# A change to a kernel

A Trainium2 kernel in Tile for eight cores. Each change is traced through the code before it is run; then its result is given, and at the end why.

## The inputs

From the reference program:

~~~python
kernel_name = 'mk_prb_d1_jaxref_r4_7a048c'
~~~

The reference program's inputs, by name, type and shape, before any split over the cores:

~~~text
L0_attn_x: bfloat16 [16, 512, 256]
L0_attn_w_down_q: bfloat16 [128, 256]
L0_attn_w_down_kv: bfloat16 [128, 256]
L0_attn_w_up_q: bfloat16 [1024, 128]
L0_attn_w_up_k: bfloat16 [1024, 128]
L0_attn_w_up_v: bfloat16 [1024, 128]
L0_attn_w_out: bfloat16 [256, 1024]
L0_attn_ln_scale: bfloat16 [256]
L0_attn_ln_bias: bfloat16 [256]
L0_ffn_centroids: bfloat16 [8, 256]
L0_ffn_ln_g: bfloat16 [256]
L0_ffn_ln_b: bfloat16 [256]
L0_ffn_w1: bfloat16 [8, 256, 1024]
L0_ffn_b1: bfloat16 [8, 1024]
L0_ffn_w2: bfloat16 [8, 1024, 256]
L0_ffn_b2: bfloat16 [8, 256]
~~~

## The kernel

This version passes the check below.

~~~python
from contextlib import nullcontext
import numpy as np
from statistics import NormalDist
import concourse.bass as bass
import concourse.tile as tile
from concourse import mybir
from concourse.kernels.custom_comms.mesh import tile_mesh_allgather_device
from concourse.replica_groups import get_cc_xor_peer_info
AF = mybir.ActivationFunctionType
ALU = mybir.AluOpType
AX = mybir.AxisListType
F32 = mybir.dt.float32
F16 = mybir.dt.float16
BF = mybir.dt.bfloat16
I32 = mybir.dt.int32
EPS = 1e-5
GROUPS = [list(range(8))]
SHARD = ("core_a", "core_b", "hbm")
T, E, C = 8192, 8, 1024
OFF = 14
STEPS = 2
FFN_AT = 11
OP0_AT = 12
def input_shard_spec():
    return {
        "L0_attn_x": (SHARD, None, None),
        "L0_ffn_w1": (SHARD, None, None),
        "L0_ffn_b1": (SHARD, None),
        "L0_ffn_w2": (SHARD, None, None),
        "L0_ffn_b2": (SHARD, None),
    }
def _consts():
    f = 1.0 / 10000.0 ** (np.arange(0, 64, 2, dtype=np.float32) / 64)
    f = np.concatenate([f, f])[::2]
    col = np.arange(512)
    ang = np.outer(f, ((col % 128) * 4 + col // 128).astype(np.float32))
    cos = np.concatenate([np.cos(ang)] * 4, 0).astype(np.float16)
    s = np.sin(ang)
    sin = np.concatenate([-s, s, -s, s], 0).astype(np.float16)
    nd = NormalDist()
    cf = np.zeros((128, 64), np.float32)
    for e in range(7):
        q = 1 / (8 - e)
        z = nd.inv_cdf(1 - q)
        cf[:, e] = z
        cf[:, 8 + e] = 1 / ((T - C * e) * nd.pdf(z))
        cf[:, 16 + e] = OFF * cf[:, 8 + e]
    for e in range(8):
        cf[:, 24 + e] = C * e - 1
    p = np.arange(128)
    for i in range(8):
        cf[:, 32 + i] = p * 8 + i
    cf[:, 40] = 8 * p
    iota = np.zeros((8, 128), np.float16)
    for i in range(8):
        iota[i] = p * 8 + i
    iota = np.broadcast_to(iota.reshape(1, 1024), (128, 1024)).astype(np.float16)
    tri = np.triu(np.ones((128, 128), np.float32), 1)
    ident = np.eye(128, dtype=np.float32)
    ones = np.ones((128, 128), np.float32)
    f32c = np.concatenate([cf, ident, tri, ones], 1)
    sel = np.zeros((128, 2, 128), np.float16)
    for j in range(2):
        sel[j, j] = 1
        sel[64 + j, j] = 1
    f16c = np.concatenate([cos, sin, iota, ident.astype(np.float16), sel.reshape(128, 256)], 1).astype(np.float16)
    return f32c, f16c
def kernel(tc: tile.TileContext, ins: dict, outs: list) -> None:
    nc = tc.nc
    V, S, PE, G = nc.vector, nc.scalar, nc.tensor, nc.gpsimd
    out = outs[0]
    f32c, f16c = _consts()
    d_f32 = nc.inline_tensor(f32c, name="cf32")
    d_f16 = nc.inline_tensor(f16c, name="cf16")
    fall = nc.dram_tensor("fall", [T, 256], BF)
    pid = nc.partition_id()
    hall = nc.dram_tensor("hall", [T, 256], F16)
    with tc.sbuf_pool(name="k", bufs=1) as kp, tc.sbuf_pool(name="w", bufs=2) as wp, \
            tc.sbuf_pool(name="st", bufs=3) as st, tc.psum_pool(name="ps", bufs=1) as pp:
        def ex_tile():
            return pp.tile([128, 2, 512], F32, name="ex", tag="ex", bufs=3)
        def mx_tile(dt=F32, n=512):
            if dt == F32:
                return pp.tile([128, 512], F32, name="mx", tag="av", bufs=1)[:, 0:n]
            return pp.tile([128, 2, 1024], dt, name="mx", tag="ex", bufs=3)[:, 0, 0:n]
        def rt_tile(n, dt=F32):
            return pp.tile([128, n], dt, name="rt", tag="rt", bufs=1)
        xt = kp.tile([128, 8, 256], BF, name="xt")
        xin = ins["L0_attn_x"].rearrange("b (p q) d -> b p q d", q=4)
        nc.sync.dma_start(out=xt[:, 0:4, :], in_=xin[0])
        nc.scalar.dma_start(out=xt[:, 4:8, :], in_=xin[1])
        rows = kp.tile([32, 128], BF, name="rows")
        def row_load(r0_, r1_, nm, pat):
            nc.sync.dma_start(out=rows[r0_:r1_, :], in_=ins["L0_" + nm].rearrange(pat, p=128))
        cf = kp.tile([128, 448], F32, name="cf")
        nc.sync.dma_start(out=cf[:], in_=d_f32[:, :])
        ch = kp.tile([128, 2048 + 128 + 256], F16, name="ch")
        row_load(0, 2, "attn_ln_scale", "(c p) -> c p")
        row_load(2, 4, "attn_ln_bias", "(c p) -> c p")
        row_load(4, 6, "ffn_ln_g", "(c p) -> c p")
        row_load(6, 8, "ffn_ln_b", "(c p) -> c p")
        row_load(8, 16, "ffn_b1", "o (c p) -> (o c) p")
        row_load(16, 32, "ffn_centroids", "e (c p) -> (e c) p")
        nc.scalar.dma_start(out=ch[:], in_=d_f16[:, :])
        wnat = kp.tile([128, 2, 256], BF, name="wnat")
        nc.sync.dma_start(out=wnat[:, 0, :], in_=ins["L0_attn_w_down_q"][:, :])
        nc.sync.dma_start(out=wnat[:, 1, :], in_=ins["L0_attn_w_down_kv"][:, :])
        early = kp.tile([128, 8192], BF, name="early", tag="big")
        unat = early[:, 0:3072].rearrange("p (k a j) -> p k a j", k=3, a=8)
        onat = early[:, 3072:5120].rearrange("p (a j) -> p a j", a=2)
        xT = early[:, 5120:7168].rearrange("p (c t) -> p c t", c=2)
        for k, n in enumerate(("q", "k", "v")):
            nc.sync.dma_start(out=unat[:, k], in_=ins["L0_attn_w_up_" + n].rearrange("(a p) j -> p a j", p=128))
        nc.sync.dma_start(out=onat, in_=ins["L0_attn_w_out"].rearrange("(a p) j -> p a j", p=128))
        w1 = kp.tile([128, 2, 1024], BF, name="w1")
        w2 = kp.tile([128, 8, 256], BF, name="w2")
        b2 = kp.tile([128, 256], BF, name="b2")
        def ffn_loads():
            nc.sync.dma_start(out=w1[:], in_=ins["L0_ffn_w1"].rearrange("o (c p) f -> p (o c) f", p=128))
            nc.sync.dma_start(out=w2[:], in_=ins["L0_ffn_w2"].rearrange("o (c p) f -> p (o c) f", p=128))
            nc.sync.dma_start(out=b2[:], in_=ins["L0_ffn_b2"][:, :].to_broadcast([128, 256]))
        zc, invc, tgc, ebc, iotar, pcol = (cf[:, 0:7], cf[:, 8:15], cf[:, 16:23], cf[:, 24:32], cf[:, 32:40], cf[:, 40:41])
        ident32, tri, ones32 = cf[:, 64:192], cf[:, 192:320], cf[:, 320:448]
        cosT, sinT, iota16 = ch[:, 0:512], ch[:, 512:1024], ch[:, 1024:2048]
        ident16 = ch[:, 2048:2176]
        sel16 = ch[:, 2176:2432].rearrange("p (j m) -> p j m", j=2)
        identb = kp.tile([128, 128], BF, name="identb")
        V.tensor_copy(out=identb[:], in_=ident32)
        onesb = kp.tile([128, 128], BF, name="onesb")
        V.memset(onesb[:], 1.0)
        avgb = kp.tile([128, 128], BF, name="avgb")
        G.memset(avgb[:], 1.0 / 128.0)
        warm = kp.tile([128, 1], F32, name="warm")
        V.memset(warm[:], 1.0)
        S.activation(out=warm[:], in_=warm[:], func=AF.Sqrt)
        mv = kp.tile([128, 8, 2], F32, name="mv")
        rr = kp.tile([128, 2, 8], F32, name="rr")
        hat = kp.tile([128, 8, 256], F16, name="hat", tag="hat")
        hT = kp.tile([128, 2, 1024], F16, name="hT")
        pc = kp.tile([128, 32], F32, name="pc")
        mcol = mv[:, :, 0:1].rearrange("p i o -> p (i o)")
        r0 = rr[:, 0, :]
        r1 = rr[:, 1, :]
        def norm_tokens(b):
            ts = slice(4 * b, 4 * b + 4)
            for i in range(4 * b, 4 * b + 4):
                bs = st.tile([128, 6], F32, name="bs")
                V.bn_stats(out=bs[:], in_=xt[:, i, :])
                V.bn_aggr(out=mv[:, i, :], in_=bs[:])
            vcol = mv[:, ts, 1:2].rearrange("p i o -> p (i o)")
            V.tensor_scalar(out=rr[:, 0, ts], in0=vcol, scalar1=1.0 + EPS, scalar2=EPS * EPS, op0=ALU.mult, op1=ALU.add)
            V.tensor_scalar(out=rr[:, 1, ts], in0=vcol, scalar1=EPS, scalar2=None, op0=ALU.add)
            S.activation(out=rr[:, :, ts], in_=rr[:, :, ts], func=AF.Sqrt)
            V.reciprocal(rr[:, :, ts], rr[:, :, ts])
            for i in range(4 * b, 4 * b + 4):
                V.tensor_scalar(out=hat[:, i, :], in0=xt[:, i, :], scalar1=mv[:, i, 0:1], scalar2=r0[:, i:i + 1], op0=ALU.subtract, op1=ALU.mult)
        def norm_transposes(b):
            tp = pp.tile([128, 2, 1024], F16, name="mx", tag="ex", bufs=3)
            for c in range(2):
                for i in range(4):
                    PE.transpose(tp[:, c, i * 128:(i + 1) * 128], hat[:, 4 * b + i, c * 128:(c + 1) * 128], ident16)
                dst = hT[:, c, b * 512:(b + 1) * 512]
                if c == 0:
                    S.activation(out=dst, in_=tp[:, c, 0:512], func=AF.Identity, scale=pc[:, c:c + 1], bias=pc[:, 2 + c:3 + c])
                else:
                    V.tensor_scalar(out=dst, in0=tp[:, c, 0:512], scalar1=pc[:, c:c + 1], scalar2=pc[:, 2 + c:3 + c], op0=ALU.mult, op1=ALU.add)
        norm_tokens(0)
        pc_ps = rt_tile(32, BF)
        PE.transpose(pc_ps[:], rows[:], identb[0:32, 0:32])
        V.tensor_copy(out=pc[:], in_=pc_ps[:])
        wdT = kp.tile([128, 2, 2, 128], BF, name="wdT")
        tp = mx_tile(BF, 512)
        for k in range(2):
            for c in range(2):
                PE.transpose(tp[:, (2 * k + c) * 128:(2 * k + c + 1) * 128], wnat[:, k, c * 128:(c + 1) * 128], identb[:])
        S.copy(out=wdT[:].rearrange("p a b c -> p (a b c)"), in_=tp[:])
        norm_transposes(0)
        wuT = kp.tile([128, 3, 1024], BF, name="wuT")
        def wu_unit(k):
            tp = mx_tile(BF, 1024)
            for a in range(8):
                PE.transpose(tp[:, a * 128:(a + 1) * 128], unat[:, k, a, :], identb[:])
            if k == 2:
                S.copy(out=wuT[:, k, :], in_=tp[:])
                return
            for eo in range(2):
                dst = wuT[:, k, :].rearrange("p (h o f) -> p o h f", o=2, f=32)[:, eo]
                src = tp[:].rearrange("p (h f o) -> p o h f", o=2, f=32)[:, eo]
                if k == 0:
                    S.activation(out=dst, in_=src, func=AF.Copy, scale=0.125)
                else:
                    V.tensor_copy(out=dst, in_=src)
        wu_unit(0)
        wu_unit(1)
        every = kp.tile([128, 8, 80], F32, name="every")
        def scores():
            gc = kp.tile([128, 2, 8], F32, name="gc")
            for c in range(2):
                V.tensor_scalar(out=gc[:, c, :], in0=pc[:, 16:32].rearrange("p (e c) -> p c e", c=2)[:, c, :],
                                scalar1=pc[:, 4 + c:5 + c], scalar2=None, op0=ALU.mult)
            gb = kp.tile([128, 2, 16], BF, name="gb")
            V.tensor_copy(out=gb[:, :, 0:8], in_=gc[:])
            V.tensor_tensor(out=gb[:, :, 8:16], in0=gc[:], in1=gb[:, :, 0:8], op=ALU.subtract)
            for c in range(2):
                tp = mx_tile(BF, 1024)
                for i in range(8):
                    PE.transpose(tp[:, i * 128:(i + 1) * 128], xt[:, i, c * 128:(c + 1) * 128], identb[:])
                S.copy(out=xT[:, c, :], in_=tp[:])
            sc = rt_tile(144)
            for i in range(8):
                for c in range(2):
                    PE.matmul(sc[:, i * 16:(i + 1) * 16], lhsT=xT[:, c, i * 128:(i + 1) * 128], rhs=gb[:, c, :], start=(c == 0), stop=(c == 1))
            for c in range(2):
                PE.matmul(sc[:, 128:144], lhsT=onesb[:], rhs=gb[:, c, :], start=(c == 0), stop=(c == 1))
            scs = kp.tile([128, 9, 2, 8], F32, name="scs")
            V.tensor_copy(out=scs[:].rearrange("p i h e -> p (i h e)"), in_=sc[:])
            sx = kp.tile([128, 9, 8], F32, name="sx")
            V.tensor_tensor(out=sx[:], in0=scs[:, :, 0, :], in1=scs[:, :, 1, :], op=ALU.add)
            own80 = kp.tile([128, 80], F32, name="own")
            own = own80[:, 0:64].rearrange("p (e i) -> p e i", e=8)
            tmp = kp.tile([128, 8, 8], F32, name="tmp")
            V.tensor_tensor(out=tmp[:], in0=mcol.unsqueeze(1).to_broadcast([128, 8, 8]), in1=sx[:, 8, :].unsqueeze(2).to_broadcast([128, 8, 8]), op=ALU.mult)
            V.tensor_tensor(out=tmp[:], in0=sx[:, 0:8, :].rearrange("p i e -> p e i"), in1=tmp[:], op=ALU.subtract)
            V.tensor_tensor(out=own, in0=tmp[:], in1=r0.unsqueeze(1).to_broadcast([128, 8, 8]), op=ALU.mult)
            V.tensor_tensor(out=tmp[:], in0=own, in1=own, op=ALU.mult)
            V.tensor_reduce(out=own80[:, 64:72], in_=own, axis=AX.X, op=ALU.add)
            V.tensor_reduce(out=own80[:, 72:80], in_=tmp[:], axis=AX.X, op=ALU.add)
            lp = rt_tile(16)
            PE.matmul(lp[:], lhsT=ones32, rhs=own80[:, 64:80], start=True, stop=True)
            ms = kp.tile([128, 16], F32, name="ms")
            V.tensor_scalar(out=ms[:], in0=lp[:], scalar1=1.0 / C, scalar2=None, op0=ALU.mult)
            V.tensor_scalar(out=own80[:, 64:72], in0=ms[:, 0:8], scalar1=1.0 / 8, scalar2=None, op0=ALU.mult)
            V.tensor_tensor(out=ms[:, 0:8], in0=ms[:, 0:8], in1=ms[:, 0:8], op=ALU.mult)
            V.tensor_tensor(out=ms[:, 8:16], in0=ms[:, 8:16], in1=ms[:, 0:8], op=ALU.subtract)
            V.tensor_scalar(out=ms[:, 8:16], in0=ms[:, 8:16], scalar1=1.0 / 64, scalar2=0.0, op0=ALU.mult, op1=ALU.max)
            S.activation(out=own80[:, 72:80], in_=ms[:, 8:16], func=AF.Sqrt)
            S.activation(out=warm[:], in_=own80[:, 72:73], func=AF.Exp, scale=0.0)
            tile_mesh_allgather_device(tc, every[:], own80[:], "R p f -> S p R f", replica_groups=GROUPS)
        woT = kp.tile([128, 8, 256], BF, name="woT")
        base = kp.tile([128, 8, 256], F32, name="base")
        def wo_unit(a):
            tp = mx_tile(BF, 1024)
            for h in range(8):
                PE.transpose(tp[:, h * 128:(h + 1) * 128], onat[:, a, h * 128:(h + 1) * 128], identb[:])
            S.copy(out=woT[:, :, a * 128:(a + 1) * 128], in_=tp[:].rearrange("p (h o) -> p h o", h=8))
        def base_unit(i):
            G.tensor_scalar(out=base[:, i, :], in0=xt[:, i, :], scalar1=rc[:, 0, i:i + 1], scalar2=rc[:, 1, i:i + 1], op0=ALU.mult, op1=ALU.add)
        hg = kp.tile([128, 8, 256], F16, name="hg")
        fT = kp.tile([128, 2, 1024], F16, name="fT")
        gl = kp.tile([128, 8, 1024], F16, name="gl", tag="big")
        fo = kp.tile([128, 8, 256], BF, name="fo")
        fg = kp.tile([128, 8, 256], BF, name="fg", tag="hat")
        def ffn_gather(h):
            for i in range(4 * h, 4 * h + 4):
                G.indirect_dma_start(out=hg[:, i, :], out_offset=None, in_=hall[:, :], in_offset=bass.IndirectOffsetOnAxis(ap=tok[:, i:i + 1], axis=0))
        cur = [(0, 0)]
        late = []
        def flush_late():
            while late:
                late.pop(0)()
        tok = kp.tile([128, 8], I32, name="tok")
        slot = kp.tile([128, 8], I32, name="slot")
        def routing():
            ev = every[:, :, 0:64].rearrange("p r (e i) -> p e r i", e=8)
            rtr = rt_tile(512)
            sg = kp.tile([128, 16], F32, name="sg")
            V.tensor_reduce(out=sg[:], in_=every[:, :, 64:80].rearrange("p r s -> p s r"), axis=AX.X, op=ALU.add)
            t0 = kp.tile([128, 7], F32, name="t0")
            inv = kp.tile([128, 7], F32, name="inv")
            tg = kp.tile([128, 7], F32, name="tg")
            V.tensor_tensor(out=t0[:], in0=zc, in1=sg[:, 8:15], op=ALU.mult)
            V.tensor_tensor(out=t0[:], in0=t0[:], in1=sg[:, 0:7], op=ALU.add)
            V.tensor_tensor(out=inv[:], in0=invc, in1=sg[:, 8:15], op=ALU.mult)
            V.tensor_tensor(out=tg[:], in0=tgc, in1=sg[:, 8:15], op=ALU.mult)
            O = kp.tile([128, 9, 64], F32, name="O")
            V.memset(O[:, 0, :], 0.0)
            V.memset(O[:, 8, :], 1.0)
            pend = []
            last = [None]
            def after():
                return tc.issue_after(last[0]) if last[0] is not None else nullcontext()
            def chain(op):
                last[0] = op.ins
                return op
            def flush():
                for f in pend:
                    f()
                pend.clear()
            def as_ri(ap):
                return ap.rearrange("p (r i) -> p r i", r=8)
            def masked(o_ap, e):
                m = st.tile([128, 64], F32, name="m", bufs=4)
                V.scalar_tensor_tensor(out=as_ri(m[:]), in0=as_ri(o_ap), scalar=-1e30, in1=ev[:, e], op0=ALU.mult, op1=ALU.add)
                return m
            def count(m, t, target, col):
                junk = st.tile([128, 64], F32, name="junk", bufs=4)
                cnt = st.tile([128, 1], F32, name="cnt", bufs=4)
                last[0] = V.tensor_scalar(out=junk[:], in0=m[:], scalar1=t, scalar2=-target / 128.0, op0=ALU.is_ge, op1=ALU.add, accum_out=cnt[:]).ins
                pend.append(lambda: PE.matmul(rtr[:, col:col + 1], lhsT=ones32, rhs=cnt[:], start=True, stop=True))
                return junk
            class StageA:
                def __init__(self, e, o_ap):
                    self.e, self.k = e, 0
                    self.m = masked(o_ap, e)
                    self.t = t0[:, e:e + 1]
                    self.ask()
                def ask(self):
                    count(self.m, self.t, C - OFF, 400 + self.k)
                def step(self):
                    tn = st.tile([128, 1], F32, name="tn", bufs=8)
                    V.scalar_tensor_tensor(out=tn[:], in0=rtr[:, 400 + self.k:401 + self.k], scalar=inv[:, self.e:self.e + 1], in1=self.t, op0=ALU.mult, op1=ALU.add)
                    self.t = tn[:]
                    self.k += 1
                    if self.k < STEPS:
                        self.ask()
                    else:
                        th = st.tile([128, 1], F32, name="that", bufs=4)
                        V.tensor_tensor(out=th[:], in0=self.t, in1=tg[:, self.e:self.e + 1], op=ALU.subtract)
                        self.that = th
            sel = kp.tile([128, 8, 64], F32, name="sel")
            cum = kp.tile([128, 8, 64], F32, name="cum")
            ne = kp.tile([128, 8], F32, name="ne")
            def scan(e):
                V.tensor_tensor(out=sel[:, e, :], in0=O[:, e + 1, :], in1=O[:, e, :], op=ALU.subtract)
                V.tensor_tensor_scan(out=cum[:, e, :], data0=ones32[:, 0:1].to_broadcast([128, 64]), data1=sel[:, e, :], initial=0.0, op0=ALU.mult, op1=ALU.add)
            def at(k, h):
                while cur[0] != (k, h):
                    yield
            a = StageA(0, O[:, 0, :])
            yield from at(3, 3)
            flush()
            yield from at(4, 0)
            a.step()
            yield from at(4, 3)
            flush()
            yield from at(0, 0)
            a.step()
            for e in range(7):
                t = a.t
                m = masked(O[:, e, :], e)
                junk = count(m, t, C, 410)
                yield from at(0, 3)
                flush()
                yield from at(1, 0)
                bm = st.tile([128, 64], F32, name="bm")
                V.scalar_tensor_tensor(out=bm[:], in0=junk[:], scalar=-1e30, in1=m[:], op0=ALU.mult, op1=ALU.add)
                t8 = st.tile([128, 8], F32, name="t8")
                V.max(out=t8[:], in_=bm[:])
                for j in range(3):
                    pend.append(lambda j=j: PE.matmul(rtr[:, j * 128:(j + 1) * 128], lhsT=t8[:, j:j + 1].to_broadcast([128, 128]), rhs=ident32, start=True, stop=True))
                kk = st.tile([128, 1], F32, name="kk")
                V.tensor_scalar(out=kk[:], in0=rtr[:, 410:411], scalar1=2.0, scalar2=385.0, op0=ALU.mult, op1=ALU.add)
                nxt = None
                if e < 6:
                    oa = st.tile([128, 64], F32, name="oa")
                    V.scalar_tensor_tensor(out=oa[:], in0=m[:], scalar=a.that[:], in1=O[:, e, :], op0=ALU.is_ge, op1=ALU.add)
                    nxt = StageA(e + 1, oa[:])
                d3 = st.tile([128, 3], F32, name="d3")
                V.tensor_scalar(out=d3[:], in0=t8[:, 0:3], scalar1=t, scalar2=None, op0=ALU.subtract)
                yield from at(1, 3)
                flush()
                yield from at(2, 0)
                if nxt:
                    nxt.step()
                rk = st.tile([128, 3], F32, name="rk")
                for j in range(3):
                    yield from at(*((2, 1), (2, 3), (3, 1))[j])
                    jk = st.tile([128, 384], F16, name="jk", bufs=1)
                    S.activation(out=jk[:], in_=rtr[:, 0:384], func=AF.Sign, scale=-1.0, bias=t8[:, j:j + 1], accum_out=rk[:, j:j + 1])
                yield from at(3, 3)
                sv = st.tile([128, 1], F32, name="sv")
                eq2 = st.tile([128, 3], F32, name="eq2")
                V.scalar_tensor_tensor(out=eq2[:], in0=rk[:], scalar=kk[:], in1=d3[:], op0=ALU.is_equal, op1=ALU.mult, accum_out=sv[:])
                pend.append(lambda: PE.matmul(rtr[:, 411:412], lhsT=ones32, rhs=sv[:], start=True, stop=True))
                yield from at(4, 1)
                flush()
                yield from at(0, 0)
                thr = st.tile([128, 1], F32, name="thr")
                V.tensor_tensor(out=thr[:], in0=rtr[:, 411:412], in1=t, op=ALU.add)
                V.scalar_tensor_tensor(out=O[:, e + 1, :], in0=m[:], scalar=thr[:], in1=O[:, e, :], op0=ALU.is_ge, op1=ALU.add)
                if nxt:
                    nxt.step()
                    a = nxt
                late.append(lambda e=e: scan(e))
            flush_late()
            scan(7)
            V.tensor_copy(out=ne[:], in_=cum[:, :, 63])
            yield
            yield
            lp = rt_tile(8)
            PE.matmul(lp[:], lhsT=tri, rhs=ne[:], start=True, stop=True)
            yield
            lo = kp.tile([128, 2, 8], F32, name="lo")
            V.tensor_copy(out=lo[:, 0, :], in_=lp[:])
            V.tensor_tensor(out=lo[:, 1, :], in0=lp[:], in1=ne[:], op=ALU.add)
            tab = kp.tile([128, 2, 65], F16, name="tab")
            lod = kp.tile([128, 2], F32, name="lod")
            V.tensor_copy(out=lod[:], in_=lo[:, :, bass.ds(pid, 1)].rearrange("p a o -> p (a o)"))
            V.tensor_scalar(out=tab[:, 0, 0:64], in0=cum[:, bass.ds(pid, 1), :].rearrange("p o c -> p (o c)"), scalar1=lod[:, 0:1], scalar2=None, op0=ALU.add)
            V.tensor_copy(out=tab[:, 0, 64:65], in_=pcol)
            V.tensor_scalar(out=tab[:, 1, :], in0=tab[:, 0, :], scalar1=-1.0, scalar2=None, op0=ALU.mult)
            gq = kp.tile([128, 2, 1024], F16, name="gq")
            for a in range(2):
                V.tensor_scalar(out=gq[:, a, :], in0=iota16, scalar1=lod[:, a:a + 1], scalar2=None, op0=ALU.is_ge)
            tokf = kp.tile([128, 8], F32, name="tokf")
            for h in range(2):
                yield
                yield
                ls = rt_tile(260)
                for j in range(4):
                    i = 4 * h + j
                    for a in range(2):
                        PE.matmul(ls[:, j * 65:(j + 1) * 65], lhsT=gq[:, a, i * 128:(i + 1) * 128], rhs=tab[:, a, :], start=(a == 0), stop=(a == 1))
                yield
                lv = ls[:].rearrange("p (j c) -> p j c", j=4)
                le = st.tile([128, 4, 64], F16, name="le")
                V.tensor_tensor(out=le[:], in0=lv[:, :, 0:64], in1=iotar[:, 4 * h:4 * h + 4].unsqueeze(2).to_broadcast([128, 4, 64]), op=ALU.is_le)
                cr = st.tile([128, 4], F32, name="cr")
                V.tensor_reduce(out=cr[:], in_=le[:], axis=AX.X, op=ALU.add)
                V.scalar_tensor_tensor(out=tokf[:, 4 * h:4 * h + 4], in0=cr[:], scalar=128.0, in1=lv[:, :, 64], op0=ALU.mult, op1=ALU.add)
                c3 = st.tile([128, 4], I32, name="c3")
                V.tensor_copy(out=c3[:], in_=cr[:])
                V.tensor_scalar(out=c3[:], in0=c3[:], scalar1=7, scalar2=None, op0=ALU.bitwise_and)
                V.scalar_tensor_tensor(out=tok[:, 4 * h:4 * h + 4], in0=c3[:], scalar=-127.0, in1=tokf[:, 4 * h:4 * h + 4], op0=ALU.mult, op1=ALU.add)
                ffn_gather(h)
            yield
            b8 = kp.tile([128, 8], F32, name="b8")
            V.tensor_tensor(out=b8[:], in0=lo[:, 0, :], in1=ebc, op=ALU.add)
            sl = kp.tile([128, 8, 8], F32, name="sl")
            V.tensor_tensor(out=sl[:], in0=cum[:, :, bass.ds(pid * 8, 8)], in1=b8[:].unsqueeze(2).to_broadcast([128, 8, 8]), op=ALU.add)
            V.tensor_tensor(out=sl[:], in0=sl[:], in1=sel[:, :, bass.ds(pid * 8, 8)], op=ALU.mult)
            slf = kp.tile([128, 8], F32, name="slf")
            V.tensor_reduce(out=slf[:], in_=sl[:].rearrange("p e i -> p i e"), axis=AX.X, op=ALU.add)
            V.tensor_copy(out=slot[:], in_=slf[:])
        def ffn_h1():
            for c in range(2):
                tp = mx_tile(F16, 1024)
                for i in range(8):
                    PE.transpose(tp[:, i * 128:(i + 1) * 128], hg[:, i, c * 128:(c + 1) * 128], ident16)
                S.activation(out=fT[:, c, :], in_=tp[:], func=AF.Identity, scale=pc[:, 4 + c:5 + c], bias=pc[:, 6 + c:7 + c])
                yield
            for f in range(8):
                hp = ex_tile()
                for h in range(2):
                    for c in range(2):
                        PE.matmul(hp[:, h, :], lhsT=w1[:, c, f * 128:(f + 1) * 128], rhs=fT[:, c, h * 512:(h + 1) * 512], start=(c == 0), stop=(c == 1))
                S.activation(out=gl[:, f, :], in_=hp[:].rearrange("p a b -> p (a b)"), func=AF.Gelu_apprx_tanh, bias=pc[:, 8 + f:9 + f])
                yield
        def ffn_w2():
            for i in range(8):
                fp = rt_tile(256) if i % 2 else mx_tile(F32, 256)
                for f in range(8):
                    PE.matmul(fp[:], lhsT=gl[:, f, i * 128:(i + 1) * 128], rhs=w2[:, f, :], start=(f == 0), stop=False)
                PE.matmul(fp[:], lhsT=avgb[:], rhs=b2[:], start=False, stop=True)
                S.copy(out=fo[:, i, :], in_=fp[:])
                if i < 7:
                    yield
                if i % 4 == 3:
                    h = i // 4
                    tile_mesh_allgather_device(tc, fall[:, :].rearrange("(r p h i) d -> h p r (i d)", r=8, p=128, h=2)[h], fo[:, 4 * h:4 * h + 4, :].rearrange("p i d -> p (i d)"),
                                               "R p f -> S p R f", replica_groups=GROUPS, stream="fo%d" % h)
            for i in range(8):
                G.indirect_dma_start(out=fg[:, i, :], out_offset=None, in_=fall[:, :], in_offset=bass.IndirectOffsetOnAxis(ap=slot[:, i:i + 1], axis=0))
            yield
        def ffn_add(i):
            V.tensor_tensor(out=base[:, i, :], in0=base[:, i, :], in1=fg[:, i, :], op=ALU.add)
        res = kp.tile([128, 8, 256], BF, name="res")
        cosb = cosT.unsqueeze(1).to_broadcast([128, 2, 512])
        sinb = sinT.unsqueeze(1).to_broadcast([128, 2, 512])
        class Batch:
            def __init__(self, b):
                self.b = b
                self.cT = wp.tile([128, 2, 512], F16, name="cT")
                self.Q1 = wp.tile([128, 2, 8, 512], F16, name="Q1", tag="Q1")
                self.vv = wp.tile([128, 4, 16, 65], F16, name="vv")
                G.memset(self.vv[:, :, :, 64:65], 1.0)
                self.q2 = {}
            def qkv(self):
                cT, Q1, vv, b = self.cT, self.Q1, self.vv, self.b
                hp = ex_tile()
                for k in range(2):
                    for c in range(2):
                        PE.matmul(hp[:, k, :], lhsT=wdT[:, k, c, :], rhs=hT[:, c, b * 512:(b + 1) * 512], start=(c == 0), stop=(c == 1))
                S.copy(out=cT[:, 0, :], in_=hp[:, 0, :])
                (S.copy if b else V.tensor_copy)(out=cT[:, 1, :], in_=hp[:, 1, :])
                yield
                for g in range(4):
                    for k in range(2):
                        hp = ex_tile()
                        for j in range(2):
                            p = 2 * g + j
                            PE.matmul(hp[:, j, :], lhsT=wuT[:, k, p * 128:(p + 1) * 128], rhs=cT[:, k, :], start=True, stop=True)
                        (V.tensor_copy if k == 1 and b == 0 else S.copy)(out=Q1[:, k, 2 * g:2 * g + 2, :], in_=hp[:])
                        yield
                for kc in range(4):
                    hp = ex_tile()
                    for j in range(2):
                        PE.matmul(hp[:, j, :], lhsT=cT[:, 1, kc * 128:(kc + 1) * 128], rhs=wuT[:, 2, j * 512:(j + 1) * 512], start=True, stop=True)
                    S.copy(out=vv[:, kc, :, 0:64], in_=hp[:].rearrange("p a (h d) -> p (a h) d", d=64))
                    yield
            def swap(self, c, k):
                Q2 = wp.tile([128, 2, 512], F16, name="Q2", bufs=4)
                self.q2[(c, k)] = Q2
                for blk in range(4):
                    o = blk ^ 1
                    self.dma = nc.sync.dma_start(out=Q2[o * 32:(o + 1) * 32], in_=self.Q1[blk * 32:(blk + 1) * 32, k, 2 * c:2 * c + 2, :])
            def rope(self, c, k, e1, e2, e3=None):
                q1 = self.Q1[:, k, 2 * c:2 * c + 2, :]
                q2 = self.q2[(c, k)][:]
                e1.tensor_tensor(out=q1, in0=q1, in1=cosb, op=ALU.mult)
                yield
                e2.tensor_tensor(out=q2, in0=q2, in1=sinb, op=ALU.mult)
                yield
                (e3 or e2).tensor_tensor(out=q1, in0=q1, in1=q2, op=ALU.add)
                yield
        nms = [kp.tile([128, 4, 128], F16, name=f"nm{k}") for k in range(4)]
        for k in range(4):
            G.memset(nms[k][:], 0.0)
        def maxq(n, qc):
            Q1, p = Bs[n // 8].Q1, n % 8
            mp = ex_tile()
            for h in range(2):
                hs = slice(64 * h, 64 * h + 64)
                PE.matmul(mp[:, h, :], lhsT=Q1[hs, 0, p, qc * 128:(qc + 1) * 128], rhs=Q1[hs, 1, p, :], start=True, stop=True)
            o = nms[n % 4][:, qc, :].rearrange("p (h c) -> p h c", h=2)[:, :, 0]
            V.tensor_reduce(out=o, in_=mp[:], axis=AX.X, op=ALU.max, negate=True)
        def maxrow(n):
            nm = nms[n % 4]
            tp = pp.tile([128, 512], F16, name="tpm", tag="av" if n <= FFN_AT else "rt", bufs=1)
            for qc in range(4):
                PE.transpose(tp[:, qc * 128:(qc + 1) * 128], nm[:, qc, :], ident16)
            ng = st.tile([128, 512], F16, name="ng", bufs=2)
            S.copy(out=ng[:], in_=tp[:])
            return ng
        def expk(Q1, P, ng, p, kc):
            hp = ex_tile()
            for h in range(2):
                hs = slice(64 * h, 64 * h + 64)
                PE.matmul(hp[:, h, :], lhsT=Q1[hs, 1, p, kc * 128:(kc + 1) * 128], rhs=Q1[hs, 0, p, :], start=True, stop=False)
            for h in range(2):
                hs = slice(64 * h, 64 * h + 64)
                PE.matmul(hp[:, h, :], lhsT=sel16[hs, 0, :], rhs=ng[hs, :], start=False, stop=True)
            S.activation(out=P[:, kc], in_=hp[:], func=AF.Exp)
        norms = []
        vvset = G.memset(onesb[0:1, 0:1], 1.0)
        class AV:
            def __init__(self, P, vv, p, oT, last):
                self.P, self.vv, self.p, self.oT, self.last = P, vv, p, oT, last
                self.oo = st.tile([128, 4, 2, 64], F16, name="oo")
                self.k = 0
            def step(self):
                h = self.k
                self.k += 1
                av = pp.tile([128, 4, 65], F32, name="av", tag="av", bufs=1)
                for qc in range(4):
                    for kc in range(4):
                        PE.matmul(av[:, qc, :], lhsT=self.P[:, kc, h, qc * 128:(qc + 1) * 128], rhs=self.vv[:, kc, 2 * self.p + h, :], start=(kc == 0), stop=(kc == 3))
                rl = st.tile([128, 4], F32, name="rl", bufs=4)
                if self.last:
                    V.reciprocal(rl[:], av[:, :, 64])
                    V.tensor_tensor(out=self.oo[:, :, h, :], in0=av[:, :, 0:64], in1=rl[:].unsqueeze(2).to_broadcast([128, 4, 64]), op=ALU.mult)
                else:
                    au = st.tile([128, 4, 65], F32, name="au")
                    S.copy(out=au[:], in_=av[:])
                    def norm():
                        V.reciprocal(rl[:], au[:, :, 64])
                        norms.append(G.tensor_tensor(out=self.oo[:, :, h, :], in0=au[:, :, 0:64], in1=rl[:].unsqueeze(2).to_broadcast([128, 4, 64]), op=ALU.mult))
                    late.append(norm)
            def finish(self, n):
                tp = pp.tile([128, 512], F16, name="tpo", tag="av" if n < FFN_AT else "rt", bufs=1)
                for qc in range(4):
                    PE.transpose(tp[:, qc * 128:(qc + 1) * 128], self.oo[:, qc].rearrange("p h d -> p (h d)"), ident16)
                (V.tensor_copy if self.last else S.copy)(out=self.oT[:, self.p, :], in_=tp[:])
        def project(b, qc):
            op = rt_tile(256) if qc % 2 else mx_tile(F32, 256)
            for a in range(8):
                PE.matmul(op[:], lhsT=oTs[b][:, a, qc * 128:(qc + 1) * 128], rhs=woT[:, a, :], start=(a == 0), stop=(a == 7))
            return op
        fins = {}
        def emit(i):
            b, qc = divmod(i, 4)
            if b not in fins:
                if b == 0:
                    fins[b] = kp.tile([128, 4, 8, 256], BF, name="fin", tag="big")
                else:
                    fins[b] = wp.tile([128, 4, 8, 256], BF, name="fin1", tag="Q1")
            dst = fins[b][:, qc]
            with tc.collective(replica_groups=GROUPS, shared_outs=[dst], sems=1, stream="out%d" % i) as tcc:
                (recv,) = tcc.sems
                for arm in tc.SwitchCoreId([mybir.EngineType.Pool, mybir.EngineType.SP], n=128):
                    rank = arm.logical % 8
                    first = arm.logical - rank
                    peers = [get_cc_xor_peer_info(first + r, r) for r in range(8)]
                    to = peers[rank]
                    tcc.remote_dma(dst[:, rank, :], res[:, i, :], remote_sem=recv, pid=to.peer_pid, routing_id=to.peer_routing_id, dma_engine_mask=to.peer_dma_mask)
                    if rank == 0:
                        tcc.wait_inc(recv, sum(q.peer_dma_mask.bit_count() for q in peers), acquire=[dst])
                        nc.sync.dma_start(out=of[b, :, :, qc, :], in_=dst)
        def outproj0():
            for i in range(4):
                op = project(0, i)
                V.tensor_tensor(out=base[:, i, :], in0=op[:], in1=base[:, i, :], op=ALU.add)
                yield
            yield
            yield
            for i in range(4):
                V.tensor_tensor(out=res[:, i, :], in0=base[:, i, :], in1=fg[:, i, :], op=ALU.add)
                emit(i)
                yield
        def outproj1():
            for i in range(4, 8):
                ffn_add(i)
            for i in range(4, 8):
                op = project(1, i - 4)
                V.tensor_tensor(out=res[:, i, :], in0=op[:], in1=base[:, i, :], op=ALU.add)
                emit(i)
        of = out.rearrange("b s d -> (b s) d").rearrange("(r b p q) d -> b p r q d", r=8, b=2, q=4)
        def run_all(gen):
            for _ in gen:
                pass
        B0, B1 = Batch(0), Batch(1)
        Bs = (B0, B1)
        def b1_units():
            g = B1.qkv()
            next(g)
            yield
            for c in range(4):
                for k in range(2):
                    next(g)
                    B1.swap(c, k)
                    yield
            for _ in g:
                yield
        def b1_rope(t):
            i, j = divmod(t - 5, 4)
            if j == 0 and 0 <= i < 8:
                mults[i] = B1.rope(i // 2, i % 2, G, G, G)
                for _ in range(2):
                    with tc.issue_after(norms[-2].ins if len(norms) > 1 else vvset.ins):
                        next(mults[i])
            if j == 2 and 0 <= i < 8:
                with tc.issue_after(norms[-2].ins if len(norms) > 1 else vvset.ins):
                    run_all(mults[i])
                    if i == 7:
                        tile_mesh_allgather_device(tc, hall[:, :].rearrange("(r p i) d -> p r (i d)", r=8, p=128), hat[:].rearrange("p i d -> p (i d)"),
                                                   "R p f -> S p R f", replica_groups=GROUPS)
        mults = {}
        q0 = B0.qkv()
        next(q0)
        for c in range(4):
            for k in range(2):
                next(q0)
                B0.swap(c, k)
        norm_tokens(1)
        rc = kp.tile([128, 2, 8], F32, name="rc")
        V.tensor_scalar(out=rc[:, 0, :], in0=r1, scalar1=2.0, scalar2=1.0, op0=ALU.mult, op1=ALU.add)
        V.scalar_tensor_tensor(out=rc[:, 1, :], in0=mcol, scalar=-2.0, in1=r1, op0=ALU.mult, op1=ALU.mult)
        scores()
        for k in range(2):
            run_all(B0.rope(0, k, V, V))
        norm_transposes(1)
        for i in range(8):
            base_unit(i)
        wu_unit(2)
        run_all(q0)
        oTs = [wp.tile([128, 8, 512], F16, name="oT") for _ in range(2)]
        rt = routing()
        bg = b1_units()
        h1 = w2g = op0 = None
        todo = [(n, qc) for n in range(16) for qc in range(4)][::-1]
        def adv_max(upto):
            if todo and todo[-1][0] <= upto:
                maxq(*todo.pop())
        with tc.manual_schedule(engines={mybir.EngineType.Activation, mybir.EngineType.PE, mybir.EngineType.DVE}):
            for qc in range(4):
                adv_max(15)
            for k in range(2):
                run_all(B0.rope(1, k, G, V))
            for _ in range(3):
                next(bg)
            ng = maxrow(0)
            prev = prev2 = prev3 = None
            def route(h):
                cur[0] = ((4 * n + kc + 1) % 5, h)
                if n or kc > 1:
                    next(rt, None)
            for n in range(16):
                b, p = n // 8, n % 8
                Q1, vv = Bs[b].Q1, Bs[b].vv
                P = wp.tile([128, 4, 2, 512], F16, name="P")
                if n in (0, 1):
                    for k in range(2):
                        run_all(B0.rope(2 + n, k, G, V))
                if n == 4:
                    with tc.issue_after(B1.dma.ins):
                        ffn_loads()
                for kc in range(4):
                    expk(Q1, P, ng, p, kc)
                    route(0)
                    while late:
                        late.pop(0)()
                    adv_max(n + 2 + (n > FFN_AT))
                    if n < 4 and kc == 3:
                        adv_max(n + 2)
                    if kc % 2 == 0 and (n or kc):
                        next(bg, None)
                    route(1)
                    b1_rope(4 * n + kc)
                    route(2)
                    if n in (6, 7) and kc == 1:
                        wo_unit(n - 6)
                    if prev and kc % 2:
                        prev.step()
                    if kc == (3 if n == 0 else 2) and n < 15:
                        ngn = maxrow(n + 1)
                    if n == FFN_AT and kc > 1:
                        if kc == 2:
                            for _ in rt:
                                cur[0] = ((cur[0][0] + (cur[0][1] == 3)) % 5, (cur[0][1] + 1) % 4)
                            hg1 = ffn_h1()
                        next(hg1)
                    if prev3 and kc == 0:
                        prev3.finish(n)
                    if op0:
                        next(op0, None)
                    route(3)
                prev3, prev2, prev = prev2, prev, AV(P, vv, p, oTs[b], n > FFN_AT)
                ng = ngn
                if n == FFN_AT:
                    for _ in hg1:
                        adv_max(n + 5)
                    run_all(ffn_w2())
                if n == OP0_AT:
                    op0 = outproj0()
            def flush():
                while late:
                    late.pop(0)()
            flush()
            prev3.finish(16)
            prev.step()
            prev2.finish(16)
            prev.step()
            run_all(op0)
            prev.finish(16)
            outproj1()
~~~

## The check

Each version is built for the chip and then run in the instruction-level simulator with its race detector on. The run must end, and the outputs must be finite and agree with the reference within bounds. A version can fail by a data race, a semaphore race, a deadlock, NaN or inf, wrong values, a read of memory that it has not written, or a refusal by the build. The simulator fills memory that was never written with NaN and refuses most reads of bytes that still belong to an earlier tile. Tile gives a tile its slot at its first write; tiles of one tag take their slots in the order in which the code first writes them, while other ready work may be reordered; a deadlock over slots is found when the kernel is built.

## Change 1, to the kernel above

~~~diff
--- before.py
+++ after.py
@@ -176,6 +176,7 @@
         S.copy(out=wdT[:].rearrange("p a b c -> p (a b c)"), in_=tp[:])
         norm_transposes(0)
         wuT = kp.tile([128, 3, 1024], BF, name="wuT")
+        wsw = kp.tile([128, 2, 256], BF, name="wsw")
         def wu_unit(k):
             tp = mx_tile(BF, 1024)
             for a in range(8):
@@ -184,6 +185,8 @@
                 S.copy(out=wuT[:, k, :], in_=tp[:])
                 return
             for eo in range(2):
+                S.activation(out=wsw[:, k, :].rearrange("p (h o f) -> p o h f", o=2, f=32)[:, 1 - eo],
+                             in_=tp[:, 0:256].rearrange("p (h f o) -> p o h f", o=2, f=32)[:, eo], func=AF.Copy, scale=1.0 if k else 0.125)
                 dst = wuT[:, k, :].rearrange("p (h o f) -> p o h f", o=2, f=32)[:, eo]
                 src = tp[:].rearrange("p (h f o) -> p o h f", o=2, f=32)[:, eo]
                 if k == 0:
@@ -486,11 +489,27 @@
                 yield
                 for g in range(4):
                     for k in range(2):
+                        if g == 0 and b == 0:
+                            q1 = Q1[:, k, 0:2, :]
+                            q2 = wp.tile([128, 2, 512], F16, name="Q2", bufs=4)
+                            ha, hb = ex_tile(), ex_tile()
+                            for h_, w_ in ((ha, wuT[:, k, 0:256]), (hb, wsw[:, k, :])):
+                                for j in range(2):
+                                    PE.matmul(h_[:, j, :], lhsT=w_[:, j * 128:(j + 1) * 128], rhs=cT[:, k, :], start=True, stop=True)
+                            if k == 0:
+                                S.copy(out=q1, in_=ha[:])
+                                S.copy(out=q2[:], in_=hb[:])
+                                ha, hb = q1, q2
+                            V.tensor_tensor(out=q1, in0=ha[:] if k else q1, in1=cosb, op=ALU.mult)
+                            V.tensor_tensor(out=q2[:], in0=hb[:], in1=sinb, op=ALU.mult)
+                            V.tensor_tensor(out=q1, in0=q1, in1=q2[:], op=ALU.add)
+                            yield
+                            continue
                         hp = ex_tile()
                         for j in range(2):
                             p = 2 * g + j
                             PE.matmul(hp[:, j, :], lhsT=wuT[:, k, p * 128:(p + 1) * 128], rhs=cT[:, k, :], start=True, stop=True)
-                        (V.tensor_copy if k == 1 and b == 0 else S.copy)(out=Q1[:, k, 2 * g:2 * g + 2, :], in_=hp[:])
+                        (V.tensor_copy if k == 1 and b == 0 and g < 3 else S.copy)(out=Q1[:, k, 2 * g:2 * g + 2, :], in_=hp[:])
                         yield
                 for kc in range(4):
                     hp = ex_tile()
@@ -650,14 +669,13 @@
         for c in range(4):
             for k in range(2):
                 next(q0)
-                B0.swap(c, k)
+                if c:
+                    B0.swap(c, k)
         norm_tokens(1)
         rc = kp.tile([128, 2, 8], F32, name="rc")
         V.tensor_scalar(out=rc[:, 0, :], in0=r1, scalar1=2.0, scalar2=1.0, op0=ALU.mult, op1=ALU.add)
         V.scalar_tensor_tensor(out=rc[:, 1, :], in0=mcol, scalar=-2.0, in1=r1, op0=ALU.mult, op1=ALU.mult)
         scores()
-        for k in range(2):
-            run_all(B0.rope(0, k, V, V))
         norm_transposes(1)
         for i in range(8):
             base_unit(i)
~~~

### Trace

1. Hunks, in the diff's order.
 - A new tile `wsw` of [128, 2, 256] BF is added in pool `kp` (SBUF, own tag, 1 buffer).
 - `wu_unit` gains an ACT write into `wsw` per `eo`, read from PSUM `tp` (tag `ex`).
 - `qkv` gains a branch for g=0, b=0. It takes two `ex` tiles and one `Q2` tile per k, runs four matmuls, and applies the rotation on DVE.
 - The Q1 evacuation for b=0, k=1, g=3 moves from DVE to ACT.
 - The swaps for c=0 and the two `B0.rope(0, k, V, V)` calls are removed.

2. Is the layout of `wsw` the rotated partner? The write goes to `"p (h o f) -> p o h f"` at `1 - eo`, with 256 = 4·2·32. The source is `tp[:, 0:256]` viewed as `(h f o)`, at `eo`. For h=0, eo=0, the even columns 0,2,..,62 land in `wsw` columns 32..63. In `wuT` the same columns land in 0..31. The removed swap did `o = blk ^ 1` over 32-partition blocks, which moves block 0 to block 1 and block 2 to block 3. An output partition of the matmul is a column of lhsT, so `hb` holds exactly those exchanged blocks. Pair j uses columns j·128 to j·128+127, two heads, in both operands. The scale is 0.125 for k=0 and 1.0 for k=1, as in `wuT`. The values match.

3. Is `wsw` written before it is read? `wu_unit(0)` and `wu_unit(1)` fill both halves (`eo` 0 and 1) of slots k=0 and k=1 before `q0` starts. `wu_unit(2)` returns before the loop, so index k=2, which would be out of range, is never formed.

4. Operands. `lhsT=w_[...]` is BF and `rhs=cT` is F16, the pair already used by the next branch. For k=1, `in0=ha[:]` is PSUM fp32 and `in1=cosb` is SBUF. The Trainium skill allows a VectorE instruction one tensor input from PSUM, and there is only one. All shapes are [128, 2, 512]. For k=0, ACT copies both PSUM tiles first; then `ha, hb = q1, q2`, and in0 is q1, followed by `q2[:]`. All the rotation inputs start at partition 0.

5. PSUM slots. Tag `ex` has 3 buffers of 4 KiB, which is six banks; `av` and `rt` take one each, so all eight are used. At k=0, `ha` and `hb` take two slots. At k=1, `ha` takes the third, and `hb` needs one released by the copies of k=0. Those copies depend only on matmuls already issued, so no circle forms. Tile orders the bank accesses itself.

6. `Q2` slots. With no `tag=`, the tag follows the name: the unassigned tiles `nm{k}` are separated only by name. B0's first writes are now q2(k=0), q2(k=1), then swaps (1,0), (1,1), (2,0), (2,1), (3,0), (3,1). For B0 that is eight tiles in 4 slots, as before. Tiles five and six wait for the first two, which free after the DVE adds inside `qkv`. Tiles seven and eight wait for `rope(1, k)`. No missing releaser appears.

7. Removed pieces. `self.q2[(0, k)]` is absent for B0, and the only reader was the removed `rope(0)`. `rope(1)` and `rope(2 + n)` for n=0,1 read c=1..3, which are still swapped because of `if c:`. B1 keeps all its swaps, so `B1.dma` is still set. The yields stay one per (g, k), so `next(q0)` counts agree.

8. Does `wsw` fit? It adds 2·256·2 = 1024 bytes per partition. `kp` bytes, with tiles padded to 32:
 - xt 4096, rows 256, cf 1792, ch 4864, wnat 1024, tag `big` 16384, w1 and w2 8192, b2 512: 37120.
 - identb, onesb, avgb 768; warm 32; mv, rr 128; tag `hat` 4096; hT 4096; pc 128; wdT 1024; wuT 6144: 53536.
 - every 2560; gc, gb 128; scs, sx, own, tmp, ms 1504; woT 4096; base 8192; hg, fT, fo 12288: 82304.
 - tok, slot 64; sg, t0, inv, tg 160; O 2304; sel, cum, ne 4128; lo, tab, lod 384; gq, tokf 4128; b8, sl, slf 320; res 4096; four nm 4096; rc 64: 102048.

9. `wp`: cT 4096, Q1 32768, vv 2·8320 = 16640, Q2 8192, P 16384, oT 16384: 94464. `st`:
 - bs 96, m 1024, junk 1024, cnt 128, tn 256, that 128, bm 768, t8 and kk 192, oa 768, d3 and rk 192: 4576.
 - jk 768, sv, eq2, thr 288, le 1536, cr and c3 192, ng 2048, oo 3072, rl 128, au 3·1056 = 3168: 15776 in all.

10. Totals: 102048 + 94464 + 15776 = 212288 before the change. The Trainium skill's SBUF page gives 224 KiB less a 16 KiB descriptor scratch, about 208 KiB, which is 212992. The earlier version leaves 704 bytes. With `wsw` the sum is 213312, 320 bytes over. Can another tag absorb it? `wsw` has its own name and no `tag=`, and no other tile shrinks; the removed swaps leave the 4 `Q2` slots standing. All three pools are open together in one `with`. Unpadded small tiles would save about 1.2 KB and let it fit, so the result leans on the 32-byte padding; SBUF used inside `tile_mesh_allgather_device` is not printed.

11. Remaining place: moving the g=3 evacuation to `S.copy` changes the engine only; ACT may read PSUM and write SBUF.

12. Weighing. The arithmetic, slots and ordering of the new rotation hold. The one fault found is space: 1024 new bytes against 704 left, met at build time before any simulated instruction. The forecast is a refusal for lack of SBUF, with uncertainty over the exact limit and padding.

Verdict before the run: the build refuses it (chance of passing: 33 in 100).

### Result

The version was refused by the build.

~~~text
ValueError: Not enough space for pool "st" with 15.40625 kb per partition, max_allocated=0 in MemoryType.SB. There was 14.9375 kb per partition left
Pool allocated at kernel.py:89
~~~

## Trying a fix

Step 10 found this fault: pool "st" needs 15.40625 kb (its 15776 bytes), but only 14.9375 kb (15296) are left, 480 short. The 1024 bytes of `wsw` are the excess. `wnat`, equally large, is dead once the `wdT` transposes end, so its slot can serve.

~~~diff
--- before.py
+++ after.py
@@ -103,5 +103,5 @@
         row_load(16, 32, "ffn_centroids", "e (c p) -> (e c) p")
         nc.scalar.dma_start(out=ch[:], in_=d_f16[:, :])
-        wnat = kp.tile([128, 2, 256], BF, name="wnat")
+        wnat = kp.tile([128, 2, 256], BF, name="wnat", tag="wn")
         nc.sync.dma_start(out=wnat[:, 0, :], in_=ins["L0_attn_w_down_q"][:, :])
         nc.sync.dma_start(out=wnat[:, 1, :], in_=ins["L0_attn_w_down_kv"][:, :])
@@ -177,5 +177,5 @@
         norm_transposes(0)
         wuT = kp.tile([128, 3, 1024], BF, name="wuT")
-        wsw = kp.tile([128, 2, 256], BF, name="wsw")
+        wsw = kp.tile([128, 2, 256], BF, name="wsw", tag="wn")
         def wu_unit(k):
             tp = mx_tile(BF, 1024)
~~~

Sharing one slot gives back 1024 bytes, so "st" sees 16320 and fits with 544 to spare. The first write of `wsw` in `wu_unit(0)` waits only for the four `wnat` transposes, which precede it and need nothing from `wsw`, so no circle forms. What remains is a second fault hidden by the refusal, in the new rotation or its `ex` and `Q2` slots; the trace found none there. Chance of passing: 88 in 100.

The patched version passed the check.

The pass confirms that the three pools fit once `wsw` shares the slot of `wnat`, and that the rotation's values hold in the simulator; the patched version was not run on a chip. The patch cures the fault and keeps the whole change. "waits only for the four `wnat` transposes" is true of the slot alone: that write also waits for the eight transposes into `tp`. It gives up room for `wsw` to be written before `wnat` is dead, an overlap that the order of the code does not have. The slot of `gq`, first written in `routing`, is another place.

## Why change 1 failed

The rule that decides the case is that pools open together must fit together, so a pool must fit in what the others leave; it comes from the build's message. The message names `st`, the last of the three in the `with`, though the change adds nothing to it. Before the change 544 bytes were to spare, and `wsw` asks for 1024.

On a chip. The build refuses this version, so no program exists and nothing reaches a chip.

The trace in hindsight. The forecast was right, by the right cause. Step 10 decided it, on the sums of steps 8 and 9. Step 10 is false in "The earlier version leaves 704 bytes" (544) and "320 bytes over" (480); its sums of the printed tiles, 212288 and 213312, are right. Step 12 repeats the slip in "704 left". The missing 160 bytes lie outside the printed tiles; where is not printed. The exact `st` total settles the padding doubt for that pool: its small tiles are padded to 32 bytes. Step 10 admitted leaving the inside of `tile_mesh_allgather_device` uncounted. No second fault was named, and none showed: the patched version keeps the new rotation.

To carry over. When a change adds a tile under its own name to a nearly full SBUF, sum all pools open together in bytes with padding, and treat a margin of a few hundred bytes as uncertain where some allocations are not printed. A tile whose last read comes before the new tile's first write can lend its slot through a shared tag.
